# A change to a kernel

A Trainium2 kernel in raw Bass. Each change is traced through the code before it is run; then its result is given, and at the end why.

## The inputs

From the reference program:

~~~python
kernel_name = 'mk_flamingo_gated_d2_seqx_r8_4a60b0'
~~~

The reference program's inputs, by name, type and shape:

~~~text
x: float32 [32, 56, 256]
ctx_1024: float32 [32, 1500, 128]
mask_BxS2_bf1: bool [32, 1500]
g_xattn: float32 [2]
g_ffn: float32 [2]
L0_xattn_Wq: float32 [256, 256]
L0_xattn_bq: float32 [256]
L0_xattn_Wk: float32 [128, 256]
L0_xattn_bk: float32 [256]
L0_xattn_Wv: float32 [128, 256]
L0_xattn_bv: float32 [256]
L0_xattn_Wkv_dca: float32 [128, 512]
L0_xattn_bkv_dca: float32 [512]
L0_xattn_qn_w: float32 [16]
L0_xattn_qn_b: float32 [16]
L0_xattn_kn_w: float32 [16]
L0_xattn_kn_b: float32 [16]
L0_xattn_kn_dca_w: float32 [16]
L0_xattn_kn_dca_b: float32 [16]
L0_xattn_Wo: float32 [256, 256]
L0_xattn_bo: float32 [256]
L0_ffn_w_gate: float32 [704, 256]
L0_ffn_w_up: float32 [704, 256]
L0_ffn_w_down: float32 [256, 704]
L0_ffn_up_reorder_index: int32 [256]
L0_ffn_down_reorder_index: int32 [704]
L1_xattn_Wq: float32 [256, 2048]
L1_xattn_Wk: float32 [128, 1024]
L1_xattn_Wv: float32 [128, 1024]
L1_xattn_Wo: float32 [2048, 256]
L1_ffn_w_gate: float32 [256, 8]
L1_ffn_w1: float32 [8, 256, 1024]
L1_ffn_w2: float32 [8, 1024, 256]
~~~

## The kernel

This version passes the check below. Parts that the changes do not touch are left out, as marked.

~~~python
from contextlib import ExitStack
import concourse.bass as bass
from concourse import mybir
from concourse.alu_op_type import AluOpType as ALU
ACT = mybir.ActivationFunctionType
AX = mybir.AxisListType
F32 = mybir.dt.float32
BF16 = mybir.dt.bfloat16
F16 = mybir.dt.float16
U32 = mybir.dt.uint32
I32 = mybir.dt.int32
U8 = mybir.dt.uint8
# ... lines 13 to 53 left out
class Ring:
    def __init__(self, full, free, **lists):
        self.full, self.free, self.lists = full, free, lists
        self.start, at = {}, {"n": 0, **{r: 0 for r in free}}
        for part in ("pro", "first", "mid", "last", "epi"):
# ... lines 59 to 64 left out
    def place(self, part, key):
        return [k for k, _r in self.lists[part]].index(key)
    def count(self, part, pair, place, reader):
# ... lines 68 to 71 left out
    def bank(self, part, key):
        return self.place(part, key) % 3
    def wait_bank(self, pe, part, pair, key):
        place = self.place(part, key)
        if place >= 3:
            reader = self.lists[part][place - 3][1]
            pe.wait_ge(self.free[reader], self.count(part, pair, place - 3, reader) + 1)
        else:
            for reader in self.free:
                at_least(pe, self.free[reader], self.count(part, pair, 0, reader))
    def wait_full(self, eng, part, pair, key):
        eng.wait_ge(self.full, self.written(part, pair, key))
    def written(self, part, pair, key):
        return self.count(part, pair, self.place(part, key), "n") + 1
    def was_read(self, part, pair, key):
        place = self.place(part, key)
        return self.count(part, pair, place, self.lists[part][place][1]) + 1
def at_least(eng, sem, value):
    if isinstance(value, int) and value <= 0:
        return
    eng.wait_ge(sem, value)
def wait_alone(k, eng, sem, value):
    eng.wait_ge(sem, value).then_inc(k.waits_passed, 1)
class Chain:
    def __init__(self, eng, sem):
        self.eng, self.sem, self.n = eng, sem, 0
    def mark(self, ins):
        ins.then_inc(self.sem, 1)
        self.n += 1
        return self.n
    def settle(self):
        self.eng.wait_ge(self.sem, self.n)
class Kit:
# ... lines 105 to 107 left out
    def sem(self, name):
        return self.keep.enter_context(self.nc.semaphore(name))
    def sems(self, *names):
        return [self.sem(n) for n in names]
    def sbuf(self, stack, name, shape, dt=F32):
        return stack.enter_context(self.nc.sbuf_tensor(name, shape, dt))
    def bank(self, n, rows, cols, at=0):
        lo = n * BANK + at
        return self.psum[rows[0]:rows[1], lo:lo + cols]
    def banks(self, n, count, rows, cols):
        return self.psum[rows[0]:rows[1], n * BANK:(n + count) * BANK].rearrange(
            "p (b c) -> p b c", c=BANK)[:, :, 0:cols]
def make_persistent(k):
# ... lines 121 to 140 left out
    k.waits_passed = k.sem("waits_passed")
# ... lines 142 to 194 left out
class Norm(Turner):
# ... lines 196 to 204 left out
    def wait_tiles(self, eng, count):
        eng.wait_ge(self.tile, NT * (self.norms - 1) + count)
# ... lines 207 to 268 left out
    k.values = [k.values_a, sb("values_b", [CH0, CHUNKS, HPAIRS * PW])]
# ... lines 270 to 283 left out
def setup(k):
# ... lines 285 to 294 left out
    with nc.Block() as block:
# ... lines 296 to 398 left out
            v.tensor_copy(k.gates[:, :], k.bank(4, (0, P), 4, 16)).then_inc(small_ready, 1)
            norm.copy_vector(v)
            for n in range(8):
                g, h = divmod(n, 2)
                v.wait_ge(q_rstd, n + 1)
                v.wait_ge(small_ready, 5)
                v.tensor_tensor(k.qhat[:, n % 2, :], k.qtmp[:, n % 2, :], k.qrs[:, n % 2, :],
                                ALU.mult).then_inc(q_hat, 1)
                v.wait_ge(q_hat, n + 1)
                v.tensor_scalar(k.q_all[:, h, g * GROUP:(g + 1) * GROUP], k.qhat[:, n % 2, :],
                                k.lnwb[:, 0:1], k.lnwb[:, 1:2], ALU.mult, ALU.add).then_inc(q_done, 1)
            v.wait_ge(q_done, 8)
            v.wait_ge(w_ready, 4)
            chain.mark(v.tensor_copy(k.q_hi[:, :, :], k.q_all[:, :, :]))
            chain.settle()
            v.tensor_tensor(k.q_lo[:, :, :], k.q_all[:, :, :], k.q_hi[:, :, :], ALU.subtract).then_inc(q_read, 1)
        @block.tensor
        def _(pe):
            pe.wait_ge(pool_own, 17)
            pe.wait_ge(ld_small, 16 * 14)
            pe.wait_ge(gates_rd, 1)
            pe.matmul(k.bank(4, (0, P), 6), k.rep16[:, :], k.small16[:, :], start=True, stop=True)
            pe.matmul(k.bank(4, (0, P), 6, 8), k.same_head[:, :], k.bias_in[:, :], start=True, stop=True)
            pe.matmul(k.bank(4, (0, P), 4, 16), k.ones_row[:, :], k.gates_th[:, :], start=True, stop=True)
            pe.wait_ge(ld_w, 16 * (5 + HPAIRS))
            pe.wait_ge(small_ready, 1)
            for h in range(2):
                pe.matmul(k.bank(5, (0, TT), D), k.bv_cols[:, h, :], k.wo0[:, h, :], start=(h == 0), stop=False)
            pe.matmul(k.bank(5, (0, TT), D), k.ones_row[:, 0:TT], k.bo_row[:, :], start=False,
                      stop=True).then_inc(pe_small, 1)
            norm.tensor(pe)
            norm.wait_all(pe)
            pe.wait_ge(w_ready, 4)
            for n in range(9):
                if n < 8:
                    g, h = divmod(n, 2)
                    q = k.bank(n % 2, (0, P), GROUP)
                    if n >= 2:
                        pe.wait_ge(q_cen, n - 1)
                    for c in range(DK):
                        last = pe.matmul(q, k.wq[:, c, h * P:(h + 1) * P],
                                         k.normed_t[:, c, g * GROUP:(g + 1) * GROUP],
                                         start=(c == 0), stop=(c == DK - 1))
                    last.then_inc(q_full, 1)
                if n >= 1:
                    m = n - 1
                    pe.wait_ge(q_cen, m + 1)
                    if m >= 2:
                        pe.wait_ge(q_log, m - 1)
                    pe.matmul(k.bank(2 + m % 2, (0, P), GROUP), k.same_head[:, :], k.qsq[:, m % 2, :],
                              start=True, stop=True).then_inc(q_var, 1)
        @block.scalar
        def _(a):
            a.wait_ge(ld_small, 16 * 14)
            a.activation(k.gates_th[:, :], k.gates_raw[:, :], ACT.Tanh).then_inc(gates_rd, 1)
            norm.scalar(a)
            norm.copy_scalar(a)
            a.wait_ge(small_ready, 5)
            a.wait_ge(pool_own, 17)
            for n in range(9):
                if n < 8:
                    h = n % 2
                    a.wait_ge(q_full, n + 1)
                    if n >= 2:
                        a.wait_ge(q_hat, n - 1)
                        a.wait_ge(q_var, n - 1)
                    src = k.bank(n % 2, (0, P), GROUP)
                    a.activation(k.qtmp[:, h, :], src, ACT.Identity, bias=k.bias_c[:, h:h + 1]
                                 ).then_inc(act_own, 1)
                    a.activation(k.qsq[:, h, :], src, ACT.Square, bias=k.bias_c[:, h:h + 1]
                                 ).then_inc(q_cen, 1)
                if n >= 1:
                    m = n - 1
                    a.wait_ge(q_var, m + 1)
                    a.activation(k.qlog[:, m % 2, :], k.bank(2 + m % 2, (0, P), GROUP), ACT.Ln,
                                 bias=k.eps_qk[:, 0:1]).then_inc(q_log, 1)
                    a.wait_ge(q_log, m + 1)
                    if m >= 2:
                        a.wait_ge(q_hat, m - 1)
                    a.activation(k.qrs[:, m % 2, :], k.qlog[:, m % 2, :], ACT.Exp, scale=-0.5
# ... lines 479 to 486 stand in the diff
    if part == "first" and not odd and unit in ("OT", "C", "Y"):
        return False
    return not (part == "last" and odd and unit in PREP0)
def pieces0(unit):
    if unit in ("PD", "OT", "ODT", "Y"):
        return 1, "v"
    if unit in ("C", "WD"):
# ... lines 494 to 500 stand in the diff
    return expand0([(odd, u) for odd in range(2) for j in range(CHUNKS) for side in SLOTS0[j] for u in side
                    if runs0(part, odd, u)])
def pair_loop(eng, body):
    body("first", 0)
    with eng.Fori(1, PAIRS - 1) as pair:
        body("mid", pair)
    body("last", PAIRS - 1)
def layer0_attention(k):
    nc, i = k.nc, k.i
    (full, free_a, free_v, s_full, shift_done, exp_done, pv_done, rstd, khat, keys_fin, hi_done, lo_done, q_ready, dup_rows, row_ready,
     o_read, rs_own, rsd_own, att_ready, resid_done, loaded, consts) = k.sems(*("a0_" + n for n in (
         "shared_full", "shared_free_a", "shared_free_v", "scores_full", "shift_done", "exp_done", "pv_done", "rstd", "khat", "keys_fin", "hi_done",
         "lo_done", "q_ready", "dup_rows", "row_ready", "o_read", "rs_own", "rsd_own", "att_ready", "resid_done",
         "loaded", "consts")))
    ring = Ring(full, {"a": free_a, "v": free_v}, pro=expand0([(1, u) for u in PREP0]), first=order0("first"),
                mid=order0("mid"), last=order0("last"), epi=expand0([(0, u) for u in ("OT", "C", "Y")]))
    stacked = k.sems("a0_stacked0", "a0_stacked1")
    LOADS = 4
    STACKS = 12
    CONSTS = 8
    S, O, SHARED = 0, 4, 5
    def spans(b):
        return [(0, SPAN0, 0)] + ([(SPAN0, BANK, 1)] if b == 2 else [])
    def scores_bank(j, rows):
        return k.banks(S + 2 * (j % 2), 2, rows, HALF)
    def chunk_cols(j):
        return j // 4, (j % 4) * CH0
    def pair_block(bank, m):
        at = 64 * (m % 2)
        return k.bank(bank, (at, at + PW), TT, (m // 2) * TT)
    with nc.Block() as block:
        @block.sync
        def _(sp):
            def load(batch):
                for b in range(3):
                    sp.dma_start(
                        k.rows_raw[:, 4 * b:4 * b + 4, :],
                        i["ctx"][bass.ds(batch, 1), b * STEP0:b * STEP0 + SPAN0, :].rearrange(
                            "o (c p) d -> p (o c) d", p=CH0)).then_inc(loaded, 16)
                sp.dma_start(k.rows_d[:, :],
                             i["ctx"][bass.ds(batch, 1), MAIN:KEYS, :].rearrange("o p d -> p (o d)")
                             ).then_inc(loaded, 16)
            def stack(nb, nxt):
                for h in range(2):
                    wait_alone(k, sp, hi_done, 2 * nb + h + 1)
                    for part in (0, 2):
                        for p in range(4):
                            sp.dma_start(k.key_stack[nxt][32 * part:32 * part + 32, 4 * h + p, :, :],
                                         k.key_hi[32 * p:32 * p + 32, h, :, :]).then_inc(stacked[h], 16)
                    wait_alone(k, sp, lo_done, 2 * nb + h + 1)
                    for p in range(4):
                        sp.dma_start(k.key_stack[nxt][32:64, 4 * h + p, :, :],
                                     k.key_lo[32 * p:32 * p + 32, h, :, :]).then_inc(stacked[h], 16)
            def body(part, pair):
                for odd in range(2):
                    batch = 2 * pair + odd
                    if part == "last" and odd:
                        continue
                    if part != "last":
                        wait_alone(k, sp, full, ring.written(part, pair, (odd, "T", 2)))
                        load(batch + 2)
                    wait_alone(k, sp, s_full, CHUNKS * batch + 1)
                    stack(batch + 1, 1 - odd)
            load(0)
            sp.wait_ge(full, ring.written("pro", 0, (1, "T", 2)))
            load(1)
            stack(0, 0)
            pair_loop(sp, body)
        @block.tensor
        def _(pe):
            def weighted(bank, values, probs, n, start, stop):
                flat = probs[0:n, :, :].rearrange("p h c -> p (h c)")
                for m in range(HPAIRS):
                    last = pe.matmul(pair_block(bank, m), values[:, m * PW:(m + 1) * PW],
                                     flat[:, m * TT:(m + 1) * TT], start=start and m < 2, stop=stop,
                                     skip_group_check=True)
                return last
            def scored(dst, half, odd, b, cols):
                for m in range(4 * half, 4 * half + 4):
                    last = pe.matmul(dst[:, (m % 4) * TT:(m % 4 + 1) * TT],
# ... lines 581 to 583 left out
            def piece(part, pair, key, batch):
                odd, name, b = key
                ring.wait_bank(pe, part, pair, key)
                nxt = 1 - odd
                at = SHARED + ring.bank(part, key)
                if name == "T":
# ... lines 590 to 596 left out
                elif name[0] == "K":
# ... lines 598 to 602 left out
                elif name[0] == "V":
                    last = pe.matmul(k.bank(at, (0, P), BANK), k.same_head[:, :], k.ksq[:, b, :],
                                     start=True, stop=True)
                elif name == "WD":
                    last = pe.matmul(k.bank(at, (0, DCA), D), k.ctx_t[:, 2, SPAN0:BANK],
                                     k.wkv_d[:, D:2 * D], start=True, stop=True)
                elif name[0] == "W":
# ... lines 610 to 613 left out
                elif name[0] == "M":
# ... lines 615 to 620 left out
                elif name == "R":
# ... lines 622 to 625 left out
                elif name == "SD":
                    last = scored(k.bank(at, (0, DCA), HALF), b, odd, 2, slice(SPAN0, BANK))
                elif name == "PD":
                    pe.wait_ge(free_a, ring.was_read(part, pair, (odd, "SD", 1)))
                    last = weighted(at, k.values_d[odd], k.probs_d, DCA, True, True)
                elif name in ("OT", "ODT"):
                    src = k.sums_t if name == "OT" else k.sums_dt
                    if name == "OT":
                        pe.wait_ge(o_read, batch)
                    else:
                        pe.wait_ge(free_v, ring.was_read(part, pair, (odd, "PD", 0)))
# ... lines 637 to 639 left out
                elif name == "C":
# ... lines 641 to 643 left out
                else:
                    pe.wait_ge(free_a, ring.was_read(part, pair, (odd, "C", 0)))
# ... lines 646 to 649 left out
            def unit(part, pair, odd, name, batch):
                if name[0] == "K":
                    pe.wait_ge(free_a, ring.was_read(part, pair, (odd, "T", 2)))
                if name[0] == "V":
                    pe.wait_ge(free_a, ring.was_read(part, pair, (odd, "K" + name[1], 2)))
                for b in range(pieces0(name)[0]):
                    piece(part, pair, (odd, name, b), batch)
            def scores(part, batch, odd, j):
                if j == 0:
                    pe.wait_ge(row_ready, batch + 1)
                if not (part == "first" and odd == 0 and j < 2):
                    pe.wait_ge(exp_done, CHUNKS * batch + j - 1)
                b, c = chunk_cols(j)
                for half in range(2):
                    last = scored(scores_bank(j, (0, CH0))[:, half, :], half, odd, b, slice(c, c + CH0))
                last.then_inc(s_full, 1)
            def values(batch, odd, j):
                pe.wait_ge(exp_done, CHUNKS * batch + j + 1)
                if j == 0:
                    pe.wait_ge(dup_rows, batch + 1)
                    at_least(pe, o_read, batch)
                weighted(O, k.values[odd][:, j, :], k.probs[j % 2], CH0, j == 0, j == CHUNKS - 1
                         ).then_inc(pv_done, 1)
            def body(part, pair):
                for odd in range(2):
                    batch = 2 * pair + odd
                    for j in range(CHUNKS):
                        scores(part, batch, odd, j)
                        before, after = SLOTS0[j]
                        for name in before:
                            if runs0(part, odd, name):
                                unit(part, pair, odd, name, batch)
                        if j > 0:
                            values(batch, odd, j - 1)
                        elif not (part == "first" and odd == 0):
                            values(batch - 1, 1 - odd, CHUNKS - 1)
                        for name in after:
                            if runs0(part, odd, name):
                                unit(part, pair, odd, name, batch)
            pe.wait_ge(consts, CONSTS)
            for name in PREP0:
                unit("pro", 0, 1, name, -1)
            pair_loop(pe, body)
            values(BATCH - 1, 1, CHUNKS - 1)
            for name in ("OT", "C", "Y"):
                unit("epi", PAIRS, 0, name, BATCH)
        def read_values(copy, name, b, nxt, at):
            if name == "WD":
                dst, src = k.values_d[nxt][:, :], k.bank(at, (0, DCA), D)
                return copy(dst.rearrange("p (h s) -> p h s", s=VW)[:, :, 0:HD0],
                            src.rearrange("p (h d) -> p h d", d=HD0))
            j = 6 * int(name[1]) + 2 * b
            dst, src = k.values[nxt][:, j:j + 2, :], k.bank(at, (0, CH0), 2 * D)
            return copy(dst.rearrange("p j (h s) -> p (j h) s", s=VW)[:, :, 0:HD0],
                        src.rearrange("p (g d) -> p g d", d=HD0))
        @block.scalar
        def _(a):
            def unit(part, pair, odd, name, batch):
                for b in range(pieces0(name)[0]):
                    key = (odd, name, b)
                    at = SHARED + ring.bank(part, key)
                    ring.wait_full(a, part, pair, key)
                    if name == "T":
                        n = spans(b)[-1][1]
                        last = a.activation(k.ctx_t[:, b, 0:n], k.bank(at, (0, P), n), ACT.Identity)
                    elif name[0] == "K":
                        h = int(name[1])
                        for dst, f in ((k.kc[:, h, b, :], ACT.Identity), (k.ksq[:, b, :], ACT.Square)):
                            for lo, hi, dca in spans(b):
                                c = (4 if dca else 2) + h
                                last = a.activation(dst[:, lo:hi], k.bank(at, (0, P), hi - lo, lo), f,
                                                    bias=k.bias_c[:, c:c + 1])
                    elif name[0] == "V":
                        if b == 0:
                            at_least(a, khat, 2 * (batch + 1) + int(name[1]))
                        last = a.activation(k.krs[:, b, :], k.bank(at, (0, P), BANK), ACT.Ln,
                                            bias=k.eps_qk[:, 0:1])
                    elif name[0] == "W":
                        last = read_values(lambda o, s: a.activation(o, s, ACT.Identity), name, b, 1 - odd, at)
                    elif name == "SD":
                        last = a.activation(k.probs_d[:, b, :], k.bank(at, (0, DCA), HALF), ACT.Exp, scale=SCALE0)
                    elif name == "C":
                        last = a.activation(k.att_t[:, :, 1 - odd, :],
                                            k.bank(at, (0, P), TT).rearrange("p (e q) -> p e q", q=SEQ),
                                            ACT.Identity)
                    last.then_inc(free_a, 1)
# ... lines 736 to 742 stand in the diff
                    for j in range(CHUNKS):
                        n = CHUNKS * batch + j
                        a.wait_ge(s_full, n + 1)
                        if not (part == "first" and odd == 0 and j < 2):
                            a.wait_ge(pv_done, n - 1)
                        a.activation(k.probs[j % 2][0:CH0, :, :], scores_bank(j, (0, CH0)), ACT.Exp,
# ... lines 749 to 760 stand in the diff
        @block.vector
        def _(v):
            def copy_sums(dst, bank):
                for at in (0, 64):
                    last = v.tensor_copy(dst[at:at + PW, :], k.bank(bank, (at, at + PW), HALF))
                return last
            def read_sums(batch):
                v.wait_ge(pv_done, CHUNKS * batch + CHUNKS)
                copy_sums(k.sums_t, O).then_inc(o_read, 1)
            def divided(at, read, count, own, rsum, rpar, parts):
                tiles = k.bank(at, (0, TT), BANK).rearrange("p (m c) -> p m c", c=64)[:, :, 0:PW].rearrange(
                    "p m (e s) -> p m e s", s=VW)
                v.reciprocal(rsum[:, :, :], tiles[:, :, :, HD0]).then_inc(own, 1)
                v.wait_ge(own, 3 * count + 1)
                v.tensor_tensor(rpar[:, :, :], rsum[:, :, :],
                                k.col_parity[:, :].unsqueeze(1).to_broadcast([TT, HPAIRS, 2]), ALU.mult
                                ).then_inc(own, 1)
                v.wait_ge(own, 3 * count + 2)
                v.tensor_tensor(parts[:, :, :, :], tiles[:, :, :, 0:HD0],
                                rpar[:, :, :].unsqueeze(3).to_broadcast([TT, HPAIRS, 2, HD0]), ALU.mult
                                ).then_inc(free_v, 1)
                v.wait_ge(free_v, read)
            def normalise_keys(nb, h):
                v.wait_ge(rstd, 2 * nb + h + 1)
                v.tensor_tensor(k.kc[:, h, :, :], k.kc[:, h, :, :], k.krs[:, :, :], ALU.mult
                                ).then_inc(khat, 1)
                v.wait_ge(khat, 2 * nb + h + 1)
                v.tensor_scalar(k.kc[:, h, :, 0:SPAN0], k.kc[:, h, :, 0:SPAN0],
                                k.lnwb[:, 2:3], k.lnwb[:, 3:4], ALU.mult, ALU.add)
                v.tensor_scalar(k.kc[:, h, 2, SPAN0:BANK], k.kc[:, h, 2, SPAN0:BANK],
                                k.lnwb[:, 4:5], k.lnwb[:, 5:6], ALU.mult, ALU.add).then_inc(keys_fin, 1)
            def low_keys(nb, h):
                v.wait_ge(hi_done, 2 * nb + h + 1)
                v.tensor_tensor(k.key_lo[:, h, :, :], k.kc[:, h, :, :], k.key_hi[:, h, :, :], ALU.subtract
                                ).then_inc(lo_done, 1)
            def unit(part, pair, odd, name, batch):
                for b in range(pieces0(name)[0]):
                    piece(part, pair, odd, name, b, batch)
                if name == f"M{HPAIRS - 1}":
                    v.wait_ge(free_v, ring.was_read(part, pair, (odd, name, 2)))
                    v.tensor_reduce(k.shift_col[:, 0, :], k.maxima[:, :, 0:3], AX.X, ALU.max, negate=True)
                    v.tensor_reduce(k.shift_col[:, 1, :], k.maxima[:, :, 3:4], AX.X, ALU.max, negate=True
                                    ).then_inc(shift_done, 1)
                elif name == "R":
                    v.wait_ge(free_v, ring.was_read(part, pair, (odd, "R", 1))).then_inc(row_ready, 1)
            def piece(part, pair, odd, name, b, batch):
                key = (odd, name, b)
                at, read = SHARED + ring.bank(part, key), ring.was_read(part, pair, key)
                ring.wait_full(v, part, pair, key)
                if name == "PD":
                    last = copy_sums(k.sums_dt, at)
                elif name == "ODT":
                    divided(at, read, batch, rsd_own, k.rsum_d, k.rpar_d, k.parts_d)
                    v.tensor_tensor(k.att_d[:, :, :], k.parts_d[:, :, 0, :], k.parts_d[:, :, 1, :], ALU.add
                                    ).then_inc(rsd_own, 1)
                    return
                elif name == "OT":
                    prev = batch - 1
                    at_least(v, att_ready, prev)
                    divided(at, read, prev, rs_own, k.rsum, k.rpar, k.parts)
                    v.wait_ge(rsd_own, 3 * prev + 3)
                    v.tensor_tensor(k.att_half[:, :, :], k.parts[:, :, 0, :], k.att_d[:, :, :], ALU.add
                                    ).then_inc(rs_own, 1)
                    v.wait_ge(rs_own, 3 * prev + 3)
# ... lines 825 to 832 stand in the diff
                        c = 3 if dca else b
                        last = v.tensor_reduce(k.maxima[:, m, c:c + 1], k.bank(at, (0, TT), hi - lo, lo),
                                               AX.X, ALU.max)
                elif name == "R":
                    last = v.tensor_copy(
                        k.q_diag[1 - odd][PARTS:PARTS + 2, 4 * b:4 * b + 4, :, :].rearrange(
                            "p m e q -> p (m e q)"), k.bank(at, (PARTS, PARTS + 2), HALF))
                elif name == "Y":
                    v.tensor_tensor(k.ytmp[:, :], k.bank(at, (0, TT), D), k.bo_b[:, :], ALU.add
                                    ).then_inc(free_v, 1)
                    v.wait_ge(free_v, read)
                    row = k.resid[:, bass.ds(pair - 1, 1), :].rearrange("p o d -> p (o d)")
                    v.scalar_tensor_tensor(out=row, in0=k.ytmp[:, :], scalar=k.gates[0:TT, 0:1],
                                           in1=row, op0=ALU.mult, op1=ALU.add).then_inc(resid_done, 1)
                    return
                last.then_inc(free_v, 1)
            def body(part, pair):
                for odd in range(2):
                    batch = 2 * pair + odd
                    if not (part == "first" and odd == 0):
                        read_sums(batch - 1)
# ... lines 854 to 860 stand in the diff
                            if j in (3, 5):
                                normalise_keys(batch + 1, (j - 3) // 2)
                            if j in (4, 6):
                                low_keys(batch + 1, (j - 4) // 2)
            v.wait_ge(consts, CONSTS)
            for h in range(2):
# ... lines 867 to 873 stand in the diff
            for name in ("OT", "Y"):
                unit("epi", PAIRS, 0, name, BATCH)
            v.wait_ge(resid_done, PAIRS)
        @block.gpsimd
        def _(g):
            g.memset(k.kc[:, :, :, :], 0.0).then_inc(consts, 1)
            g.memset(k.ksq[:, :, :], 0.0).then_inc(consts, 1)
            g.memset(k.sums_t[:, :], 0.0).then_inc(consts, 1)
            g.memset(k.sums_dt[:, :], 0.0).then_inc(consts, 1)
            for n in range(2):
                g.memset(k.values[n][:, :, :], 1.0).then_inc(consts, 1)
# ... lines 885 to 892 stand in the diff
                g.tensor_tensor(
                    k.q_diag[nxt][0:PARTS, :, :, :],
                    k.q_stack[:, :, bass.ds(nb * SEQ, SEQ)].unsqueeze(2).to_broadcast([PARTS, HPAIRS, 2, SEQ]),
                    k.row_parity[:, :].unsqueeze(1).unsqueeze(3).to_broadcast([PARTS, HPAIRS, 2, SEQ]),
                    ALU.mult).then_inc(q_ready, 1)
# ... lines 898 to 905 stand in the diff
                    batch = 2 * pair + odd
                    if not (part == "last" and odd):
                        prepare(batch + 1, 1 - odd, CHUNKS * batch, values_read(part, pair, odd))
            prepare(0, 0, 0, values_read("pro", 0, 1))
            pair_loop(g, body)
INNER = 704
IC = 6
ITAIL = INNER - 5 * P
IPAD = IC * P
IHALF = INNER // 2
FP8_MAX = 448.0
EXP_BITS = 0x7F800000
FP8_LEAST = 2.0 ** -6
FP8_MAGIC = 1.5 * 2.0 ** 20
def ffn_memory(k, s):
    sb = lambda name, shape, dt=F32: k.sbuf(s, name, shape, dt)
    k.up_row_i = sb("up_row_i", [1, D], I32)
    k.down_row_i = sb("down_row_i", [1, INNER], I32)
    k.up_row = sb("up_row", [1, D])
    k.down_row = sb("down_row", [1, INNER])
    k.down_col = sb("down_col", [P, IC], I32)
    k.ones = sb("ones", [P, P])
    k.feature_i = sb("feature_i", [P, IC], I32)
    k.feature = sb("feature", [P, IC])
    k.up_count = sb("up_count", [P, DK])
    k.down_count = sb("down_count", [P, IC])
    k.diag = sb("diag", [P, 2, P])
    k.count_b = sb("count_b", [P, D])
    k.up_mask = sb("up_mask", [P, D])
    k.down_mask = sb("down_mask", [P, IPAD])
    k.amax_w = sb("amax_w", [P, 2 * IC + DK])
    k.inv_w = sb("inv_w", [P, 2 * IC + DK])
    k.gate_scale = sb("gate_scale", [TT, IPAD])
    k.up_scale = sb("up_scale", [TT, IPAD])
    k.down_scale = sb("down_scale", [TT, D])
    k.qg_t = sb("qg_t", [P, DK, INNER], BF16)
    k.qu_t = sb("qu_t", [P, DK, INNER], BF16)
    k.qd_t = sb("qd_t", [P, IC, D], BF16)
    k.amax_x = sb("amax_x", [TT, NT])
    k.inv_x = sb("inv_x", [TT, NT])
    k.scale_x = sb("scale_x", [TT, NT])
    k.amax_t = sb("amax_t", [TT, NT])
    k.inv_t = sb("inv_t", [TT, NT])
    k.scale_t = sb("scale_t", [TT, NT])
    k.qx_t = sb("qx_t", [P, DK, TOK], BF16)
    with ExitStack() as prep:
        k.wg = sb2(k, prep, "wg", [P, IC, D])
        k.wu = sb2(k, prep, "wu", [P, IC, D])
        k.wd = sb2(k, prep, "wd", [P, DK, INNER])
        k.wtmp = sb2(k, prep, "wtmp", [P, IC * D])
        k.equal = sb2(k, prep, "equal", [P, INNER])
        k.idx_b = sb2(k, prep, "idx_b", [P, INNER])
        k.qg = sb2(k, prep, "qg", [P, IC, D], BF16)
        k.qu = sb2(k, prep, "qu", [P, IC, D], BF16)
        k.qd = sb2(k, prep, "qd", [P, DK, IPAD], BF16)
        k.xs = sb2(k, prep, "xs", [TT, NT, D])
        k.xm = sb2(k, prep, "xm", [TT, NT, D])
        k.qx = sb2(k, prep, "qx", [TT, NT, D], BF16)
    k.gate = sb("gate", [TT, NT, INNER])
    k.hidden = sb("hidden", [TT, NT, INNER])
    k.q_hidden = sb("q_hidden", [TT, 2, IPAD], BF16)
    k.qh_t = sb("qh_t", [P, 2, IC, TT], BF16)
    k.down_tmp = sb("down_tmp", [TT, 2, D])
def sb2(k, s, name, shape, dt=F32):
    return k.sbuf(s, name, shape, dt)
def round_fp8(v, chain, value, magic, out):
    chain.mark(v.tensor_scalar(magic.bitcast(U32), value.bitcast(U32), EXP_BITS, None, ALU.bitwise_and))
    chain.settle()
    chain.mark(v.tensor_scalar(magic, magic, FP8_LEAST, FP8_MAGIC, ALU.max, ALU.mult))
    chain.settle()
    chain.mark(v.tensor_tensor(value, value, magic, ALU.add))
    chain.settle()
    return v.tensor_tensor(out, value, magic, ALU.subtract)
def ffn_prepare(k):
    nc, i = k.nc, k.i
    norm = k.norm.start()
    (ld, gathered, consts, own_p, casts, vec, counted, spread, wq_done, turned, turned_read, tok_read,
     x_done, scales, ld_w) = k.sems(*("f0_" + n for n in (
         "ld", "gathered", "consts", "own_p", "casts", "vec", "counted", "spread", "wq_done",
         "turned", "turned_read", "tok_read", "x_done", "scales", "ld_w")))
    def chunk(c):
        return P if c < IC - 1 else ITAIL
    with nc.Block() as block:
# ... lines 989 to 1016 left out
        def _(pe):
# ... lines 1018 to 1025 left out
            for _name, count, _dst in spreads(k):
                for c in range(count):
# ... lines 1028 to 1066 left out
        def _(v):
# ... lines 1068 to 1075 left out
            for size, pieces, count in ((D, DK, k.up_count), (INNER, IC, k.down_count)):
# ... lines 1077 to 1084 left out
                for c in range(pieces):
# ... lines 1086 to 1088 left out
                    chain.mark(v.tensor_reduce(count[:, c:c + 1], k.equal[:, 0:size], AX.X, ALU.add))
# ... lines 1090 to 1300 left out
PREP1 = ["T", "B"] + [f"M{m}" for m in range(QT)] + ["R"]
SLOTS1 = {0: ([], []), 1: (["OT"], ["B"]), 2: (["Y"], []), 3: ([], []), 4: (["T"], []),
          5: (["M0"], ["M1"]), 6: (["M2"], ["M3"]), 7: (["M4"], ["M5"]), 8: (["M6"], []),
          9: (["R"], []), 10: ([], []), 11: ([], [])}
PREP1_ORDER = ["B", "T"] + PREP1[2:]
def runs1(part, odd, unit):
    if unit == "Y" and odd:
        return False
    if part == "first" and not odd and unit in ("OT", "Y"):
# ... lines 1310 to 1480 left out
def layer1_attention(k):
    nc, i = k.nc, k.i
    turns = Turns(PREP1_ORDER, order1("first"), order1("mid"), order1("last"), ["OT", "Y"])
# ... lines 1484 to 1489 left out
    S, O, SHARED = 0, 2, 5
    def shared(count, rows, cols):
        return k.banks(SHARED, count, rows, cols)
    def each_unit(part, odd, j, mine):
        return [name for side in SLOTS1[j] for name in side if name in mine and runs1(part, odd, name)]
    with nc.Block() as block:
# ... lines 1496 to 1519 left out
        def _(pe):
            def unit(part, pair, odd, name, number, batch):
# ... lines 1522 to 1528 left out
                elif name == "T":
# ... lines 1530 to 1533 left out
                elif name[0] == "M":
# ... lines 1535 to 1540 left out
                elif name == "R":
# ... lines 1542 to 1545 left out
                elif name == "OT":
# ... lines 1547 to 1578 left out
            def body(part, pair):
                for odd in range(2):
                    batch = 2 * pair + odd
                    for j in range(CHUNKS):
# ... lines 1583 to 1589 left out
                        elif not (part == "first" and odd == 0):
# ... lines 1591 to 1599 left out
            for name in ("OT", "Y"):
                unit("epi", PAIRS, 0, name, turns.number("epi", 0, name), BATCH)
        @block.scalar
        def _(a):
            def unit(part, pair, odd, name, number, batch):
                a.wait_ge(full, number + 1)
                if name == "T":
                    last = a.activation(k.ctx1_t[1 - odd][:, :, :], shared(3, (0, P), SPAN1), ACT.Identity)
                elif name == "B":
                    last = a.activation(k.bias_row[:, :, :], shared(3, (0, P), SPAN1), ACT.Identity)
                elif name == "OT":
# ... lines 1611 to 1613 left out
                elif name == "R":
# ... lines 1615 to 1619 left out
            def body(part, pair):
                for odd in range(2):
                    batch = 2 * pair + odd
                    for j in range(CHUNKS):
# ... lines 1624 to 1630 left out
                        for name in each_unit(part, odd, j, ("T", "B", "OT", "R")):
                            unit(part, pair, odd, name, turns.number(part, pair, (odd, name)), batch)
            for name in PREP1_ORDER:
                if name in ("T", "B", "R"):
                    unit("pro", -1, 1, name, turns.number("pro", 0, name), -1)
            pair_loop(a, body)
            unit("epi", PAIRS, 0, "OT", turns.number("epi", 0, "OT"), BATCH)
        @block.vector
        def _(v):
# ... lines 1640 to 1659 left out
            def unit(part, pair, odd, name, number, batch):
                wait_alone(k, v, full, number + 1)
                if name[0] == "M":
# ... lines 1663 to 1665 left out
                    elif m > 0:
# ... lines 1667 to 1676 left out
            def body(part, pair):
                for odd in range(2):
# ... lines 1679 to 1681 left out
                    for j in range(CHUNKS):
                        for name in each_unit(part, odd, j, ["Y"] + [f"M{m}" for m in range(QT)]):
                            unit(part, pair, odd, name, turns.number(part, pair, (odd, name)), batch)
            for m in range(QT):
                unit("pro", -1, 1, f"M{m}", turns.number("pro", 0, f"M{m}"), -1)
            pair_loop(v, body)
            read_sums(BATCH - 1)
            unit("epi", PAIRS, 0, "Y", turns.number("epi", 0, "Y"), BATCH)
            v.wait_ge(free, turns.number("epi", 0, "Y") + 1)
        @block.gpsimd
        def _(g):
            for n in range(2):
                g.memset(k.rows1[n][:, :, DC:DC + 1], 1.0).then_inc(consts, 1)
            def prepare(nb, nxt, count, turned):
# ... lines 1696 to 1700 left out
                wait_alone(k, g, q_loaded[nxt], 16 * count)
# ... lines 1702 to 1704 left out
            def body(part, pair):
                for odd in range(2):
                    if not (part == "last" and odd):
                        prepare(2 * pair + odd + 1, 1 - odd, pair + odd + 1,
                                turns.number(part, pair, (odd, "T")))
            prepare(0, 0, 1, turns.number("pro", 0, "T"))
# ... lines 1711 to 2028 left out
~~~

## The check

Each version is built for the chip and then run in the instruction-level simulator with its race detector on. The run must end, and the outputs must be finite and agree with the reference within bounds. A version can fail by a data race, a semaphore race, a deadlock, NaN or inf, wrong values, a read of memory that it has not written, or a refusal by the build. The simulator fills memory that was never written with NaN and refuses most reads of bytes that still belong to an earlier tile.

## Change 1, to the kernel above

~~~diff
--- before.py
+++ after.py
@@ -479,8 +479,8 @@
                                  ).then_inc(q_rstd, 1)
 PREP0 = ["T", "K0", "V0", "K1", "V1", "W0", "W1", "WD"] + [f"M{m}" for m in range(HPAIRS)] + ["R"]
 SLOTS0 = {0: (["SD"], ["T"]), 1: (["PD"], ["K0"]), 2: (["OT"], ["V0"]), 3: (["ODT"], ["K1"]),
-          4: (["C"], ["V1"]), 5: (["Y"], ["W0"]), 6: (["W1"], ["WD"]), 7: (["M0"], ["M1"]),
-          8: (["M2"], ["M3"]), 9: (["M4"], ["M5"]), 10: (["M6"], ["M7"]), 11: (["R"], [])}
+          4: (["C"], ["V1"]), 5: (["Y"], ["W0"]), 6: (["WD"], ["M0"]), 7: (["M1"], ["M2"]),
+          8: (["M3"], ["W1"]), 9: (["M4"], ["M5"]), 10: (["M6"], ["M7"]), 11: (["R"], [])}
 def runs0(part, odd, unit):
     if unit == "Y" and odd:
         return False
@@ -494,7 +494,7 @@
         return 1, "a"
     if unit in ("SD", "R"):
         return 2, "a" if unit == "SD" else "v"
-    return 3, "v" if unit[0] == "M" or unit == "W1" else "a"
+    return 3, "v" if unit[0] == "M" else "a"
 def expand0(units):
     return [((odd, u, n), pieces0(u)[1]) for odd, u in units for n in range(pieces0(u)[0])]
 def order0(part):
@@ -736,7 +736,6 @@
                 if name[0] == "V":
                     a.wait_ge(free_a, ring.was_read(part, pair, (odd, name, 2)))
                     a.activation(k.krs[:, :, :], k.krs[:, :, :], ACT.Exp, scale=-0.5).then_inc(rstd, 1)
-            MINE = ("T", "K0", "K1", "V0", "V1", "W0", "WD", "SD", "C")
             def body(part, pair):
                 for odd in range(2):
                     batch = 2 * pair + odd
@@ -749,12 +748,12 @@
                                      scale=SCALE0).then_inc(exp_done, 1)
                         for side in SLOTS0[j]:
                             for name in side:
-                                if name in MINE and runs0(part, odd, name):
+                                if pieces0(name)[1] == "a" and runs0(part, odd, name):
                                     unit(part, pair, odd, name, batch)
             a.preload_act_table_set("natural_log_exp_and_others")
             a.wait_ge(consts, CONSTS)
             for name in PREP0:
-                if name in MINE:
+                if pieces0(name)[1] == "a":
                     unit("pro", 0, 1, name, -1)
             pair_loop(a, body)
             unit("epi", PAIRS, 0, "C", BATCH)
@@ -825,8 +824,6 @@
                     v.tensor_tensor(k.att[:, :, :], k.parts[:, :, 1, :], k.att_half[:, :, :], ALU.add
                                     ).then_inc(att_ready, 1)
                     return
-                elif name == "W1":
-                    last = read_values(v.tensor_copy, name, b, 1 - odd, at)
                 elif name[0] == "M":
                     m = int(name[1])
                     for lo, hi, dca in spans(b):
@@ -854,7 +851,7 @@
                     for j in range(CHUNKS):
                         for side in SLOTS0[j]:
                             for name in side:
-                                if name in ("PD", "OT", "ODT", "Y", "R", "W1") or name[0] == "M":
+                                if pieces0(name)[1] == "v":
                                     if runs0(part, odd, name):
                                         unit(part, pair, odd, name, batch)
                         if not (part == "last" and odd):
@@ -867,7 +864,7 @@
                 normalise_keys(0, h)
                 low_keys(0, h)
             for name in PREP0:
-                if name[0] in "MR" or name == "W1":
+                if pieces0(name)[1] == "v":
                     unit("pro", 0, 1, name, -1)
             pair_loop(v, body)
             read_sums(BATCH - 1)
@@ -885,8 +882,7 @@
                 g.memset(k.values_d[n][:, :], 1.0).then_inc(consts, 1)
             g.wait_ge(consts, CONSTS)
             def values_read(part, pair, odd):
-                return ((free_v, ring.was_read(part, pair, (odd, "W1", 2))),
-                        (free_a, ring.was_read(part, pair, (odd, "WD", 0))))
+                return [ring.was_read(part, pair, (odd, *key)) for key in (("W0", 2), ("WD", 0), ("W1", 2))]
             def prepare(nb, nxt, used, values_read):
                 if not (isinstance(nb, int) and nb == 0):
                     g.wait_ge(s_full, used + 1)
@@ -898,8 +894,8 @@
                 for h in range(2):
                     wait_alone(k, g, keys_fin, 2 * nb + h + 1)
                     g.tensor_copy(k.key_hi[:, h, :, :], k.kc[:, h, :, :]).then_inc(hi_done, 1)
-                for sem, count in values_read:
-                    wait_alone(k, g, sem, count)
+                for count in values_read:
+                    wait_alone(k, g, free_a, count)
                 g.memset(k.values[nxt][0:DUP0, 4:12:4, :], 0.0).then_inc(dup_rows, 1)
             def body(part, pair):
                 for odd in range(2):
~~~

### Trace

1. The hunks, in order.
 - SLOTS0: WD moves from after-side of slot 6 to before-side of slot 6; M0 moves from slot 7 to slot 6 after-side; M1, M2 fill slot 7; M3 leads slot 8; W1 moves from slot 6 before-side to slot 8 after-side.
 - pieces0: W1's reader becomes "a", so its frees count on `free_a`, not `free_v`.
 - Scalar: `MINE` is replaced by `pieces0(name)[1] == "a"` in body and prologue.
 - Vector: the `"W1"` branch goes; the body and prologue filters become `pieces0(name)[1] == "v"`.
 - Gpsimd: `values_read` returns three `free_a` counts (W0, WD, W1); `prepare` waits each before the memset of `k.values[nxt][0:DUP0, 4:12:4, :]`.

2. Does every unit still have exactly one reader? T, K0, K1, V0, V1, W0, W1 fall through to `3, "a"`; C and WD are `1, "a"`; SD is `2, "a"`; PD, OT, ODT, Y are `1, "v"`; R is `2, "v"`; M0 to M7 are `3, "v"`. The scalar set equals the old `MINE` plus W1, and the vector set equals the old one without W1. In the prologue, vector takes M0..M7 and R, scalar the rest. All three printed uses of the filters agree, and no printed use of `MINE` remains.

3. Is the scalar W1 read legal? The branch `elif name[0] == "W"` calls `read_values(... a.activation(o, s, ACT.Identity), name, b, 1 - odd, at)`. For W1, j = 6 + 2b = 6, 8, 10, so chunks 6 to 11 are written. The source is PSUM, the destination SBUF `values`, the same shape as W0 with j = 0, 2, 4. The Trainium skill page on PSUM allows ScalarE to read PSUM.

4. Do the ring banks and counts stay consistent? `order0` is built from SLOTS0 and PE walks the same before/after order, so `place` matches issue order. Around the move, a full steady batch runs W0(3), WD(1), M0(3), M1, M2, M3, W1(3), M4. W1 piece 0 lies three places after M3 piece 0 and waits `free_v` for it. M4 piece 0 lies three after W1 piece 0 and waits `free_a`. The reader is taken from the list, so the semaphore follows the new owner. At a part start, places 0 to 2 wait for all readers' counts up to the part. `start` is filled in lines that are left out, driven by the same lists. The PSUM bank reuse is ordered.

5. Can the new W1 position deadlock? PE slot 8 issues scores 8, then M3, values 7, W1. Scores 8 need exp 6. Scalar exp 8 needs `s_full` n+1 and `pv_done` n-1, that is values through chunk 6, issued in slot 7. Values 7 need exp 7. Scalar then waits full for W1, which needs vector to have read M3. Vector reaches M3 after M2 and low_keys, none of which wait on slot 8 scalar work. PE then meets M4, freed by scalar W1. No cycle appears here.

6. Can M0 in slot 6 deadlock? Vector runs units first, then `low_keys(batch + 1, 1)` at j = 6. So vector now sits on M0 before issuing the low half for h = 1, where it formerly had issued it before any M. If M0 needed `lo_done` of h = 1, vector would wait for PE, PE for the stack DMAs, and they for vector.

7. What M0 needs: `stack` writes `k.key_stack[nxt][..., 4 * h + p, :, :]`, so index m = 0..3 depends on h = 0 alone, counted on its own `stacked[0]`; m = 4..7 on `stacked[1]`. Half 0 is finished from vector j = 3 (`normalise_keys(.,0)`), gpsimd `hi_done`, and vector j = 4 (`low_keys(.,0)`), all before slot 6. Sync issues h = 0's twelve copies before it waits on `hi_done` for h = 1. M0 to M3 stand in slots 6 to 8 and M4 in slot 9, which fits. The M wait itself is in lines 615 to 620, left out; the two separate semaphores and the index layout point to a wait per half, which closes no cycle.

8. Is q_diag ready for an earlier M0? Gpsimd's `prepare` starts at `s_full` 12*batch + 1 and gives `q_ready` before any `keys_fin` wait. `hi_done` of h = 0 comes after `q_ready` on the same engine. So stacking already lies behind it.

9. Is scalar's write of values chunks 6 to 11 ordered against PE's old reads? In batch 1, nxt = 0, last read by batch 0 chunk 11, counted at pv_done = 12. By scalar slot 8 of batch 1, exp 8 has waited pv_done 12 + 8 - 1 = 19. In batch 0, values[1] has only the memset 1.0 before it, and scalar waited `consts`. The old dup-row memset precedes those PE reads through `dup_rows`. These are closed.

10. Is the new write ordered before the zeroing and the reads? Chunks 4 and 8 are zeroed: chunk 4 comes from W0, chunk 8 from W1. Gpsimd now waits `free_a` for W0, WD and W1 of this batch. In the prologue PREP0 has W1 before WD, so the last wait is already met; in the body W1 carries the highest count. Either way all three are covered. PE values at j = 0 wait `dup_rows`, which therefore covers chunks 0 to 11. All increments on `free_a` come from ACT, a strict FIFO by the Trainium skill page on PSUM, and each wait is on a running count.

11. Does W1 issued later still read valid ctx_t? The next writer is scalar on T in slot 0 of the next batch, behind `full` for T, which PE raises after W1; MATMULs complete in program order per the Trainium skill page on TensorE. WD's values_d[nxt] was last read by PD of the previous batch, slot 1, long ordered by then.

12. What ordering leaves with vector's W1? Its full wait and its `free_v` counts go. Maxima is still rewritten on vector after the shift reductions. Vector's h = 1 low_keys is still before M1, and `lo_done` leads through the stack to M4 and so to scalar's later K writes. The last odd batch runs no PREP0 units and no `prepare`, so no missing key is looked up.

13. Weighing: the riskiest change is M0 ahead of `low_keys(.,1)`, supported by the per-half stacks although its wait is unprinted; the riskiest new access is scalar's W1 write into values, closed by `pv_done` before and the `free_a` wait before the memset after. No failure follows from the printed lines; the forecast is a pass.

Verdict before the run: it passes the check (chance of passing: 82 in 100).

### Result

The version passed the check.

## Why change 1 passed

A near version failed with a data race:

~~~text
RaceCondition: Single-core race (core 0)
WRITE(values_b) without proper synchronization with prior op WRITE(values_b) which is Pool instruction #63, but this WRITE is only synchronized with Pool instructions through #62.
Prior Instruction I-5376 :  PL Memset out=[dt.float32@values_b_set+1088:[[3264, 2], [1088, 2], [1, 272]]] mode=Const constant=0  update:S[a0_dup_rows]++1
Current Instruction I-3852 : ACT Activation wait:S[a0_shared_full]>=85 out=[dt.float32@values_b_set+2176:[[3264, 124], [17, 32], [1, 16]]] in=[dt.float32@psum_set+2560:[[4096, 124], [1, 512]], 0, 1, 0] func=ActivationFunctionType.Identity  update:S[a0_shared_free_a]++1
~~~

From that version to this one:

~~~diff
--- before.py
+++ after.py
@@ -883,5 +883,5 @@
             g.wait_ge(consts, CONSTS)
             def values_read(part, pair, odd):
-                return ring.was_read(part, pair, (odd, "WD", 0))
+                return [ring.was_read(part, pair, (odd, *key)) for key in (("W0", 2), ("WD", 0), ("W1", 2))]
             def prepare(nb, nxt, used, values_read):
                 if not (isinstance(nb, int) and nb == 0):
@@ -895,5 +895,6 @@
                     wait_alone(k, g, keys_fin, 2 * nb + h + 1)
                     g.tensor_copy(k.key_hi[:, h, :, :], k.kc[:, h, :, :]).then_inc(hi_done, 1)
-                wait_alone(k, g, free_a, values_read)
+                for count in values_read:
+                    wait_alone(k, g, free_a, count)
                 g.memset(k.values[nxt][0:DUP0, 4:12:4, :], 0.0).then_inc(dup_rows, 1)
             def body(part, pair):
~~~

The place most likely to break is the Pool memset `k.values[nxt][0:DUP0, 4:12:4, :]`, which zeroes rows in chunks 4 and 8. Chunk 4 is filled by W0 piece 2 and chunk 8 by W1 piece 1 (j = 6 + 2b = 8). In the body, SLOTS0 now puts WD before W1 (slots 6 and 8), so WD's count does not imply that W1 was read.

The passing version's `values_read` lists W0, WD and W1, and `prepare` waits `free_a` for each. W1 is now read by ScalarE (`pieces0` gives "a"), so `free_a` is the right semaphore, and in the body its W1 count lies after WD's.

The near version waited only for `(odd, "WD", 0)`. Its message names the Memset on `values_b_set+1088` with step 1088, count 2, so offsets 1088 and 2176 (chunks 4 and 8 at 272 each), and an ACT Identity write at `+2176`: W1 piece 1. ACT was ordered only through Pool #62, and the Memset is #63.

The rule, from the message: two writes to the same bytes need an order. On a chip the late copy could overwrite the zeros; that is not run.

In the prologue W1 precedes WD, so the near version's single wait there covered all three.

The trace in hindsight. The forecast was right. Step 2 miscounts: the diff prints four uses of the filters (body and prologue, on scalar and on vector), not three; all four agree, so its conclusion stands. Step 10 decided it: it found that chunk 4 comes from W0 and chunk 8 from W1, that W1 has the highest `free_a` count in the body, and that the prologue order differs; the near version's race is on exactly that chunk 8. Step 9 closed the other side, the old reads, with pv_done 19. Step 4 rested partly on the left-out filling of `start`, and step 7 on the left-out M wait, inferred from the separate `stacked` semaphores. The pass settles both doubts for the simulator: no cycle from M0 standing ahead of `low_keys` for h = 1, and no bank race.

To carry over. When a reordering moves one producer past another and a later overwrite waits on a single count of their shared semaphore, check for every order list (prologue and body) that the count waited for covers the last producer of each byte overwritten.
